# A change to a kernel

A Trainium2 kernel in raw Bass. Each change is traced through the code before it is run; then its result is given, and at the end why.

## The inputs

From the reference program:

~~~python
kernel_name = 'mk_metaformer_d1_conv_nchw256_r4_a75307'
~~~

The reference program's inputs, by name, type and shape:

~~~text
x: float32 [32, 64, 56, 56]
L0_conv_weight: float32 [64, 64, 3, 3]
L0_conv_gamma: float32 [64]
L0_conv_beta: float32 [64]
L0_ffn_Wr: float32 [64, 8]
L0_ffn_br: float32 [8]
L0_ffn_W1: float32 [8, 64, 64]
L0_ffn_b1: float32 [8, 64]
L0_ffn_g1: float32 [8, 64]
L0_ffn_be1: float32 [8, 64]
L0_ffn_m1: float32 [8, 64]
L0_ffn_v1: float32 [8, 64]
L0_ffn_W2: float32 [8, 64, 64]
L0_ffn_b2: float32 [8, 64]
L0_ffn_g2: float32 [8, 64]
L0_ffn_be2: float32 [8, 64]
L0_ffn_m2: float32 [8, 64]
L0_ffn_v2: float32 [8, 64]
L0_ffn_Wo: float32 [8, 64, 64]
L0_ffn_bo: float32 [8, 64]
~~~

## The kernel

This version passes the check below. Parts that the changes do not touch are left out, as marked.

~~~python
from contextlib import ExitStack
import concourse.bass as bass
from concourse import mybir
F32 = mybir.dt.float32
F32R = mybir.dt.float32r
F16 = mybir.dt.float16
BF16 = mybir.dt.bfloat16
I32 = mybir.dt.int32
ALU = mybir.AluOpType
ACT = mybir.ActivationFunctionType
AX = mybir.AxisListType
P = 128
B, C, H, W = 32, 64, 56, 56
E = 8
PAIRS = E // 2
RP = H // 2
KERNEL = 3
TAPS = KERNEL * KERNEL
GA = 4
KG = RP // GA
NA = KG * W
TWOS = B // 2
XRING = 2
SRING = 2
TILES = ((0, 0), (1, 1), (0, 1), (1, 0))
STEPS = 2
G = 4
BG = B // G
NG = BG * W
QUADS = E // 4
UNITS = G * QUADS
POINTS = 6
LN_EPS, BN1_EPS, BNF_EPS = 1e-5, 1e-5, 1e-3
EXP_MASK = 0x7F800000
SQRT2 = 2.0 ** 0.5
class Schedule:
    def __init__(self, t, x1, centre, power, var, root, square, inv, logits, gate, turn, wb):
        self.t, self.x1, self.centre, self.power = t, x1, centre, power
        self.var, self.root, self.square, self.inv = var, root, square, inv
        self.logits, self.gate, self.turn, self.wb = logits, gate, turn, wb
def metaformer_kernel(nc, x, cw, gamma, beta, Wr, br, W1, b1, g1, be1, m1, v1, W2, b2, g2, be2, m2, v2, Wo, bo, out):
    with ExitStack() as ctx:
        def sb(name, shape, dt, to=ctx):
            return to.enter_context(nc.sbuf_tensor(name, shape, dt))
        def sem(name):
            return ctx.enter_context(nc.semaphore(name))
        y = sb("y", [P, RP, B, W], F16)
        ident = sb("ident", [P, P], F32)
        ones64 = sb("ones64", [P, P], F32)
# ... lines 50 to 65 left out
        wT = sb("wT", [C, W], F32)
        bn = sb("bn", [P, 17], F32)
        SCALE, OFFSET, SW, OFFSET1 = bn[:, 0:1], bn[:, 1:2], bn[:, 2:3], bn[:, 16:17]
        gb = sb("gb", [P, 2], F32)
        fold = ExitStack()
        rows = sb("rows", [P, 4, E * C], F32, fold)
        cols = sb("cols", [P, 6, 2, PAIRS], F32, fold)
        wraw = sb("wraw", [P, E, C], F32, fold)
        w2raw = sb("w2raw", [P, PAIRS, C], F32, fold)
        c2sel = sb("c2sel", [P, PAIRS, 2, 2 * E], F32, fold)
        tmp = sb("tmp", [P, 2, E * C], F32, fold)
        fold.close()
        h = sb("h", [P, 2, 2, 2, NG], F32)
        v = sb("v", [P, 2, 2, 2, NG], F32)
        early = ExitStack()
        xa = sb("xa", [P, XRING, 2, GA, NA], F32, early)
        sgn = sb("sgn", [P, SRING, H + 2, W + 2], BF16, early)
        stats = sb("stats", [P, B, GA, 6], F32, early)
        cwt = sb("cwt", [P, C, 3, 3], F32, early)
        cwa = sb("cwa", [P, C * TAPS], F32, early)
        cwsign = sb("cwsign", [C, KERNEL, KERNEL, C], BF16, early)
        identb = sb("identb", [C, C], BF16, early)
        early.close()
        o = sb("o", [P, B, W], F32)
        t = sb("t", [P, G, NG], F32)
        xc = sb("xc", [P, 2, STEPS, 2, NG], F32)
        spread = sb("spread", [P, STEPS, 2, NG], F32)
        rs = sb("rs", [P, NG], F32)
        sq = sb("sq", [P, NG], F32)
        vareps = sb("vareps", [P, NG], F32)
        upper = sb("upper", [P, NG], F32)
        xin = sb("xin", [P, 2, B, W], F32)
        placed = sb("placed", [C, PAIRS * 2, W], F32)
        feat2 = sb("feat2", [P, 2, NG], F32)
        feat = sb("feat", [P, 2, W], F32)
        gate = sb("gate", [W, 2, E], F32)
        gate_e = sb("gate_e", [W, 2, E], F32)
        gate_s = sb("gate_s", [W, 2, 2], F32)
        wb = sb("wb", [P, 2, PAIRS, 2, W], F32)
        gconst = sb("gconst", [P, 2, W], F32)
        rs_rows = nc.dram_tensor("rs_rows", [2, 2, STEPS, 2, NG], F32).ap()
        gate_rows = nc.dram_tensor("gate_rows", [2, E, 2, W], F32).ap()
        ps = ctx.enter_context(nc.psum_tensor("ps", [P, 8, 512], F32))
        L1_BANKS, L2_BANKS, ACC_BANKS = 0, (2, 4), 6
        s_cw = sem("s_cw")
        s_ffn = sem("s_ffn")
        s_w2 = sem("s_w2")
        s_const = sem("s_const")
        s_zero = sem("s_zero")
        s_dve = sem("s_dve")
        f_pool = sem("f_pool")
        f_act = sem("f_act")
        f_dve = sem("f_dve")
        s_act = sem("s_act")
        s_pe = sem("s_pe")
        s_xa = [sem(f"s_xa{i}") for i in range(XRING)]
        a_centred = sem("a_centred")
        a_signed = sem("a_signed")
        a_conv = sem("a_conv")
        a_kept = sem("a_kept")
        a_stats = sem("a_stats")
        a_free = sem("a_free")
        s_centre = sem("s_centre")
        d_bn = sem("d_bn")
        s_bn = sem("s_bn")
        x_loaded = [sem(f"x_loaded{p}") for p in range(STEPS)]
        t_done = sem("t_done")
        x1_done = sem("x1_done")
        centre_done = sem("centre_done")
        xc_kept = sem("xc_kept")
        xc_done = sem("xc_done")
        var_done = sem("var_done")
        var_read = sem("var_read")
        root_steps = sem("root_steps")
        root_done = sem("root_done")
        rs_done = sem("rs_done")
        d_rs = sem("d_rs")
        rs_kept = sem("rs_kept")
        gates_kept = sem("gates_kept")
        wb_loaded = sem("wb_loaded")
        rb_loaded = [sem(f"rb_loaded{p}") for p in range(STEPS)]
        u_done = [sem(f"u_done{p}") for p in range(STEPS)]
        feat_done = sem("feat_done")
        logits_done = sem("logits_done")
        gate_sub = sem("gate_sub")
        gate_exp = sem("gate_exp")
        gate_done = sem("gate_done")
        logits_read = sem("logits_read")
        wT_full = sem("wT_full")
        wT_done = sem("wT_done")
        placed_done = sem("placed_done")
        wb_full = sem("wb_full")
        wb_done = sem("wb_done")
        g_full = sem("g_full")
        g_done = sem("g_done")
        x1g_done = sem("x1g_done")
        p_feat = sem("p_feat")
        d_gate = sem("d_gate")
        z1_full = [sem(f"z1_full{i}") for i in range(2)]
        h_done = [sem(f"h_done{i}") for i in range(2)]
        z2_full = [sem(f"z2_full{i}") for i in range(2)]
        v_done = [sem(f"v_done{i}") for i in range(2)]
        centre_free = sem("centre_free")
        logits_free = sem("logits_free")
        turn_free = sem("turn_free")
        wb_free = sem("wb_free")
        l1_free = sem("l1_free")
        l2_free = sem("l2_free")
        l3_free = sem("l3_free")
        l3_done = sem("l3_done")
        upper_done = sem("upper_done")
        out_done = sem("out_done")
        sum_done = sem("sum_done")
        stored = [sem(f"stored{g}") for g in range(G)]
        RING2 = 2
        A_BANKS, CONV_BANKS = (0, 2), (4, 6)
        N_CW, N_W2, N_FFN = 4, 3, 29
        def xa_slot(m):
            return m % XRING
        N_XA = 64
        FOLD_VAR = 3
        FOLD_ALL = 34
        HALVES = POINTS * UNITS
        STEADY = Schedule(
            t=(12, 15, 18, 21), x1=(20, 24, 26, 32), centre=(31, 43), power=(33, 45),
            var=52, root=54, square=56, inv=(58, 60), logits=85, gate=86, turn=89, wb=94)
        AHEAD = Schedule(
            t=(0, 0, 0, 0), x1=(0, 0, 0, 0), centre=(1, 2), power=(1, 2),
            var=3, root=3, square=3, inv=(3, 3), logits=5, gate=5, turn=5, wb=5)
        def places_at(when, h):
            return [g for g in range(len(when)) if when[g] == h]
        def body_of_chunks(chunk):
            for k in range(RP):
                chunk(k, k % 2, k == 0, min(RP - 1 - k, 2))
        def prep_point(prep, k, s, left, half):
            if left:
                prep(STEADY, k + 1, 1 - s, half + HALVES)
            if left > 1:
                prep(STEADY, k + 2, s, half)
        def prep_ahead(prep):
            for h in range(AHEAD.logits):
                prep(AHEAD, 0, 0, h)
        def prep_early(prep, first, end):
            for h in range(first, end):
                prep(STEADY, 1, 1, h)
        with nc.Block() as block:
            @block.sync
            def _(sp):
                for s in stored:
                    sp.sem_inc(s, 16)
                for h in range(2):
                    sp.dma_start(cwt[64 * h:64 * h + 64], cw).then_inc(s_cw, 16)
                    sp.dma_start(gb[64 * h:64 * h + 64, 0:1], gamma.rearrange("(c o) -> c o", o=1)).then_inc(s_cw, 16)
                def load_images(m):
                    if m >= XRING:
                        sp.wait_ge(a_centred, GA * (m - XRING) + GA)
                    for n in range(2):
                        for h in range(2):
                            xb = x[2 * m + (n ^ h), :, RP * h:RP * h + RP, :].rearrange("c k w -> c (k w)")
                            sp.dma_start(xa[64 * h:64 * h + 64, xa_slot(m), n].rearrange("p g e -> p (g e)"), xb).then_inc(s_xa[xa_slot(m)], 16)
                for m in range(TWOS):
                    load_images(m)
                def load_half(q, s, p):
                    images = slice(2 * BG * p, 2 * BG * p + 2 * BG)
                    for h in range(2):
                        sp.dma_start(xin[64 * h:64 * h + 64, s, images], x[images, :, RP * h + q, :].rearrange("b c w -> c b w")).then_inc(x_loaded[p], 16)
                sp.wait_ge(a_stats, 1)
                for q in range(2):
                    for p in range(STEPS):
                        if q:
                            sp.wait_ge(x_loaded[p], 32)
                        load_half(q, q, p)
                def spread_rs(q, s):
                    sp.wait_ge(rs_done, q + 1)
                    for h in range(2):
                        sp.dma_start(rs_rows[s, h].rearrange("p i n -> (p i) n"), rs[h:h + 97:32, :]).then_inc(rs_kept, 16)
                    sp.wait_ge(rs_kept, 32 * q + 32)
                    for p in range(STEPS):
                        for h in range(2):
                            sp.dma_start(spread[64 * h:64 * h + 64, p],
                                         rs_rows[s, h, p:p + 1].broadcast_to([C, 2, NG])).then_inc(rb_loaded[p], 16)
                def spread_gates(q, s):
                    sp.wait_ge(wT_done, q + 1)
                    for a in range(2):
                        sp.dma_start(gate_rows[s, :, a], wT[E * a:E * a + E, :]).then_inc(gates_kept, 16)
                    sp.wait_ge(gates_kept, 32 * q)
                    for hi in range(2):
                        sp.dma_start(wb[64 * hi:64 * hi + 64, s].rearrange("p n a w -> p (n a w)"),
                                     gate_rows[s, PAIRS * hi:PAIRS * hi + PAIRS].rearrange("(o n) a w -> o (n a w)", o=1).broadcast_to([C, NG])).then_inc(wb_loaded, 16)
                def store(k, g):
                    images = slice(BG * g, BG * g + BG)
                    sp.wait_ge(sum_done, G * k + g + 1)
                    for h in range(2):
                        sp.dma_start(out[images, :, RP * h + k, :].rearrange("b c w -> c b w"),
                                     o[64 * h:64 * h + 64, images]).then_inc(stored[g], 16)
                def chunk(k, s, first, left):
                    if left > 1:
                        sp.wait_ge(x1g_done, G * k + 2)
                        load_half(k + 2, s, 0)
                    if not first:
                        store(k - 1, G - 1)
                    if left > 1:
                        sp.wait_ge(x1g_done, G * k + G)
                        load_half(k + 2, s, 1)
                    if left:
                        spread_rs(k + 1, 1 - s)
                    for g in range(G - 2):
                        store(k, g)
                    if left:
                        spread_gates(k + 1, 1 - s)
                    store(k, G - 2)
                    if not left:
                        store(k, G - 1)
                spread_rs(0, 0)
                body_of_chunks(chunk)
                for s in stored:
                    sp.wait_ge(s, 32 * RP + 16)
            @block.gpsimd
            def _(pool):
                for s, n in (*((u, 1) for u in u_done), (feat_done, 1)):
                    pool.sem_inc(s, n)
                nc.gpsimd.memset(ident[:], 0.0).then_inc(s_const, 1)
                nc.gpsimd.memset(halves[:], 0.0).then_inc(s_const, 1)
                nc.gpsimd.memset(ones64[:], 0.0)
                nc.gpsimd.memset(var_ones[:], 0.0)
                pool.wait_ge(s_const, 2)
                nc.gpsimd.affine_select(out=ident[:], in_=ident[:], compare_op=ALU.not_equal, fill=1.0, base=0,
                                        pattern=[[-1, P]], channel_multiplier=1).then_inc(s_const, 1)
                for n, base in enumerate((0, C, -C)):
                    pool.wait_ge(s_const, 3 + n)
                    nc.gpsimd.affine_select(out=halves[:], in_=halves[:], compare_op=ALU.not_equal, fill=0.5, base=base,
                                            pattern=[[-1, P]], channel_multiplier=1).then_inc(s_const, 1)
                for h in range(2):
                    pool.wait_ge(s_const, 6 + h)
                    nc.gpsimd.memset(ones64[64 * h:64 * h + 64, 64 * h:64 * h + 64], 1.0 / C).then_inc(s_const, 1)
                for h in range(2):
                    pool.wait_ge(s_const, 8 + h)
                    nc.gpsimd.memset(var_ones[64 * h:64 * h + 64, h:h + 3:2], 1.0 / C).then_inc(s_const, 1)
                dma = pool.dma_start
                pool.wait_ge(a_centred, GA * 3)
                for i, vec in enumerate((g1, v1, g2, v2)):
                    dma(rows[:, i, :], vec.rearrange("(o e) h -> o (e h)", o=1).broadcast_to([P, E * C])).then_inc(s_ffn, 16)
                for i, vec in enumerate((g1, v1, b1, m1, be1)):
                    dma(cols[:, i, 0, :], vec.rearrange("(q two) h -> (two h) q", two=2), allow_slow_non_contiguous=True).then_inc(s_ffn, 16)
                for i, vec in enumerate((g2, v2, b2, m2, be2)):
                    for hi in range(2):
                        dma(cols[64 * hi:64 * hi + 64, i, 1, :], vec.rearrange("(t n) h -> t h n", t=2)[hi], allow_slow_non_contiguous=True).then_inc(s_ffn, 16)
                for hi in range(2):
                    dma(wraw[64 * hi:64 * hi + 64], W1.rearrange("e d h -> d e h")).then_inc(s_ffn, 16)
                    dma(wo[64 * hi:64 * hi + 64], Wo.rearrange("(t n) h c -> t h n c", t=2)[hi]).then_inc(s_ffn, 16)
                dma(gb[0:64, 1:2], beta.rearrange("(c o) -> c o", o=1)).then_inc(s_ffn, 16)
                dma(gb[64:128, 1:2], beta.rearrange("(c o) -> c o", o=1)).then_inc(s_ffn, 16)
                for hi in range(2):
                    dma(brb[:, hi, :], br.rearrange("(o e) -> o e", o=1).broadcast_to([W, E])).then_inc(s_ffn, 16)
                dma(w2raw[:], W2.rearrange("(q two) h k -> (two h) q k", two=2)).then_inc(s_w2, 16)
                pool.wait_ge(s_zero, 2)
                for hi in range(2):
                    dma(wr[64 * hi:64 * hi + 64, :], Wr).then_inc(s_ffn, 16)
                    dma(expert_const[E * hi:E * hi + E, 64 * hi:64 * hi + 64], bo).then_inc(s_w2, 16)
                T = nc.gpsimd
                count = [0]
                def step(ins):
                    count[0] += 1
                    ins.then_inc(f_pool, 1)
                    pool.wait_ge(f_pool, count[0])
                def inverse_root(var, first):
                    step(T.tensor_tensor(var, var, first, ALU.mult))
                    step(T.tensor_tensor(var, var, first, ALU.mult))
                    step(T.tensor_scalar(var, var, -0.5, 1.5, ALU.mult, ALU.add))
                    step(T.tensor_tensor(first, first, var, ALU.mult))
                def row(i):
                    return rows[:, i, :]
                def col(i):
                    return cols[:, i].rearrange("p a q -> p (a q)")
                pool.wait_ge(s_const, 10)
                pool.wait_ge(s_ffn, 16 * N_FFN)
                step(T.tensor_scalar(row(1), row(1), BNF_EPS, None, ALU.add))
                step(T.tensor_scalar(row(3), row(3), BNF_EPS, None, ALU.add))
                step(T.tensor_scalar(col(1), col(1), BNF_EPS, None, ALU.add))
                step(T.tensor_tensor(col(2), col(2), col(3), ALU.subtract))
                step(T.tensor_scalar(wr[:], wr[:], 1.0 / B, None, ALU.mult))
                pool.wait_ge(f_act, 6)
                inverse_root(row(1), tmp[:, 0, :])
                step(T.tensor_tensor(row(0), row(0), tmp[:, 0, :], ALU.mult))
                step(T.tensor_tensor(w1[:], wraw[:].rearrange("p e h -> p (e h)"), row(0), ALU.mult))
                inverse_root(col(1), col(5))
                step(T.tensor_tensor(col(1), col(5), col(0), ALU.mult))
                step(T.tensor_tensor(col(2), col(2), col(1), ALU.mult))
                step(T.tensor_tensor(bias[:].rearrange("p a q -> p (a q)"), col(2), col(4), ALU.add))
                step(T.tensor_scalar(negb2[:], bias[:, 1, :], -1.0, None, ALU.mult))
                for n in range(PAIRS):
                    for hi in range(2):
                        half = slice(64 * hi, 64 * hi + 64)
                        e = PAIRS * hi + n
                        step(T.tensor_copy(c2sel[half, n].rearrange("p a e -> p (a e)")[:, e:e + 3 * E + 1:3 * E],
                                           bias[half, 1, n:n + 1].broadcast_to([C, 2])))
                inverse_root(row(3), tmp[:, 1, :])
                step(T.tensor_tensor(row(2), row(2), tmp[:, 1, :], ALU.mult))
                pool.wait_ge(s_w2, 16 * N_W2)
                for hi in range(2):
                    half = slice(64 * hi, 64 * hi + 64)
                    step(T.tensor_tensor(w2[half], w2raw[half],
                                         row(2)[half].rearrange("p (q two k) -> p q two k", two=2, k=C)[:, :, hi, :], ALU.mult))
                def norm(q, s, p):
                    pool.wait_ge(rb_loaded[p], 32 * q + 32)
                    nc.gpsimd.tensor_tensor(xc[:, s, p], xc[:, s, p], spread[:, p], ALU.mult).then_inc(u_done[p], 1)
                FEAT_STEPS = 3
                def feature(q, s):
                    for p in range(STEPS):
                        pool.wait_ge(u_done[p], q + 2)
                    pool.wait_ge(logits_done, q + 1)
                    nc.gpsimd.tensor_tensor(feat2[:], xc[:, s, 0], xc[:, s, 1], ALU.add).then_inc(p_feat, 1)
                    for n, half in enumerate((NG // 2, NG // 4)):
                        pool.wait_ge(p_feat, FEAT_STEPS * q + n + 1)
                        nc.gpsimd.tensor_tensor(feat2[:, :, 0:half], feat2[:, :, 0:half], feat2[:, :, half:2 * half], ALU.add).then_inc(p_feat, 1)
                    pool.wait_ge(p_feat, FEAT_STEPS * q + FEAT_STEPS)
                    nc.gpsimd.tensor_tensor(feat[:], feat2[:, :, 0:W], feat2[:, :, W:2 * W], ALU.add).then_inc(feat_done, 1)
                def add_const(k, s, g):
                    if g == 0:
                        pool.wait_ge(g_done, k + 1)
                    pool.wait_ge(stored[g], 32 * k + 16)
                    images = slice(BG * g, BG * g + BG)
                    nc.gpsimd.tensor_tensor(o[:, images, :], xin[:, s, images, :], gconst[:, s:s + 1, :].broadcast_to([P, BG, W]),
                                            ALU.add).then_inc(x1g_done, 1)
                def add_upper(k, g):
                    pool.wait_ge(upper_done, G * k + g + 2)
                    pool.wait_ge(out_done, G * k + g + 2)
                    og = o[:, BG * g:BG * g + BG, :].rearrange("p b w -> p (b w)")
                    nc.gpsimd.tensor_tensor(og, og, upper[:], ALU.add).then_inc(sum_done, 1)
                def chunk(k, s, first, left):
                    for g in range(G - 1):
                        add_const(k, s, g)
                    if not first:
                        add_upper(k - 1, G - 1)
                    add_const(k, s, G - 1)
                    add_upper(k, 0)
                    if left:
                        for p in range(STEPS):
                            norm(k + 1, 1 - s, p)
                        feature(k + 1, 1 - s)
                    add_upper(k, 1)
                    add_upper(k, 2)
                    if not left:
                        add_upper(k, G - 1)
                for p in range(STEPS):
                    norm(0, 0, p)
                feature(0, 0)
                body_of_chunks(chunk)
            @block.tensor
            def _(pe):
                for s, n in ((z2_full[0], 1), (z2_full[1], 1), (l3_done, RING2), (logits_done, 1)):
                    pe.sem_inc(s, n)
                mm = nc.tensor.matmul
                pe.wait_ge(s_act, 2)
                for tap in range(TAPS):
                    for hi in range(2):
                        last = mm(ps[64 * hi:64 * hi + 64, CONV_BANKS[1] + tap // 8, C * (tap % 8):C * (tap % 8) + C], cwsign[:, tap // KERNEL, tap % KERNEL, :], identb[:],
                                  start=True, stop=True)
                last.then_inc(s_pe, 1)
                def centre_images(m, turn, slot, g):
                    if g == 0:
                        pe.wait_ge(s_xa[slot], N_XA * turn + N_XA)
                    pe.wait_ge(a_signed, GA * m + g + 1)
                    pe.sem_inc(a_free, 1)
                    for low, high in TILES:
                        rows_ = slice(64 * low, 64 * low + 64)
                        last = mm(ps[64 * high:64 * high + 64, A_BANKS[g % 2] + low, 0:NA], centre64[rows_, :],
                                  xa[rows_, slot, low ^ high, g, :], start=True, stop=True)
                    last.then_inc(a_centred, 1)
                def conv_images(m, slot, g):
                    if g == 0:
                        pe.wait_ge(a_signed, GA * m + GA + 2)
                    pe.wait_ge(a_kept, GA * m + g + 1)
                    pe.sem_inc(a_free, 1)
                    for tap in range(TAPS):
                        ky, kx = tap // KERNEL, tap % KERNEL
                        for low, high in TILES:
                            rows_ = slice(64 * low, 64 * low + 64)
                            top = RP * high + KG * g + ky
                            last = mm(ps[64 * high:64 * high + 64, CONV_BANKS[g % 2] + low, 0:NA], convw[rows_, tap, :],
                                      sgn[rows_, slot, top:top + KG, kx:kx + W], start=(tap == 0), stop=(tap == TAPS - 1))
                    last.then_inc(a_conv, 1)
                pe.wait_ge(s_centre, 1)
                for g in range(GA):
                    centre_images(0, 0, 0, g)
                pe.wait_ge(s_act, 3)
                with pe.Fori(0, TWOS // 2 - 1) as r:
                    for i in range(2):
                        for g in range(GA):
                            centre_images(2 * r + (i + 1), r + i, 1 - i, g)
                            conv_images(2 * r + i, i, g)
                for m in (TWOS - 2, TWOS - 1):
                    for g in range(GA):
                        if m + 1 < TWOS:
                            centre_images(m + 1, (m + 1) // 2, 1, g)
                        conv_images(m, m % 2, g)
                for n in range(2):
                    pe.wait_ge(a_stats, TWOS + 1 + 3 * n)
                    mm(ps[:, 0, n:n + 1], halves[:], bn[:, 4 + n:5 + n], start=True, stop=True).then_inc(s_pe, 1)
                def layer1(k, s, u, i):
                    unit, g, q = UNITS * k + u, u // QUADS, u % QUADS + QUADS * i
                    pe.wait_ge(u_done[g // 2], k + 2)
                    if i:
                        pe.wait_ge(h_done[0], unit + 1)
                    elif not (isinstance(k, int) and k == 0 and u == 0):
                        pe.wait_ge(h_done[1], unit)
                    pe.sem_inc(l1_free, 1)
                    for two in range(2):
                        for ab in range(2):
                            half = slice(64 * ab, 64 * ab + 64)
                            last = mm(ps[64 * two:64 * two + 64, L1_BANKS + ab, 0:NG], w1[half, P * q + C * two:P * q + C * two + C],
                                      xc[half, s, g // 2, ab ^ (g % 2), :], start=True, stop=True)
                    last.then_inc(z1_full[i], 1)
                def layer2(k, u, ab, first, left):
                    unit, Q = UNITS * k + u, u % QUADS
                    if ab == 0:
                        for i in range(2):
# ... lines 483 to 515 left out
                def prep(at, q, s, h):
                    Y, Z = L2_BANKS
# ... lines 518 to 538 left out
                    if h == at.logits:
# ... lines 540 to 551 left out
                        last.then_inc(logits_done, 1)
                    if h == at.turn:
                        pe.wait_ge(gate_done, q + 1)
                        if at is STEADY:
# ... lines 556 to 558 left out
                    if h == at.wb:
# ... lines 560 to 565 left out
                        if at is AHEAD:
                            for hi in range(2):
                                last = mm(ps[64 * hi:64 * hi + 64, Y + 1, 0:NG], to_half[:, hi, :], placed[:].rearrange("p a w -> p (a w)"),
                                          start=True, stop=True)
                            last.then_inc(wb_full, 1)
# ... lines 571 to 594 left out
                        prep_point(prep, k, s, left, POINTS * u + 5)
                    if not left:
                        for d in range(2):
                            layer3(k, UNITS - 1, d)
                prep_ahead(prep)
                pe.wait_ge(f_pool, FOLD_ALL)
                for a in range(2):
                    for n in range(PAIRS):
                        last = mm(ps[0:2 * E, ACC_BANKS, C * a:C * a + C], c2sel[:, n, a, :], wo[:, n, :], start=(n == 0), stop=(n == PAIRS - 1))
                last.then_inc(s_pe, 1)
                for i in range(2):
                    layer1(0, 0, 0, i)
                prep_early(prep, 0, HALVES)
                pe.wait_ge(f_dve, 1)
                prep(AHEAD, 0, 0, AHEAD.logits)
                body_of_chunks(chunk)
            @block.scalar
            def _(act):
                for s, n in ((a_signed, 2), (a_kept, 2), (upper_done, 1)):
                    act.sem_inc(s, n)
                A = nc.scalar.activation
                act.wait_ge(s_dve, 6)
                A(bn[:, 8:9], bn[:, 7:8], ACT.Sqrt, scale=1.0 / (C * TAPS - 1)).then_inc(s_act, 1)
                A(cwsign[:], cwt[0:64].rearrange("p ci ky kx -> p ky kx ci"), ACT.Sign).then_inc(s_act, 1)
                act.preload_act_table_set("natural_log_exp_and_others")
                act.wait_ge(s_pe, 1)
                A(convw[:, 0:8].rearrange("p t c -> p (t c)"), ps[:, CONV_BANKS[1], :], ACT.Copy)
                A(convw[:, 8], ps[:, CONV_BANKS[1] + 1, 0:C], ACT.Copy).then_inc(s_act, 1)
                def sign_images(m, g):
                    if g == 0 and m >= SRING:
                        act.wait_ge(a_conv, GA * (m - SRING) + GA)
                    act.wait_ge(a_centred, GA * m + g + 1)
                    rows_ = sgn[:, m % SRING, 1:H + 1, 1:W + 1].rearrange("p (two k) w -> p two k w", two=2)
                    A(rows_[:, :, KG * g:KG * g + KG, :], ps[:, A_BANKS[g % 2]:A_BANKS[g % 2] + 2, 0:NA].rearrange("p a (k w) -> p a k w", w=W),
                      ACT.Sign).then_inc(a_signed, 1)
                def keep_images(m, g):
                    act.wait_ge(a_conv, GA * m + g + 1)
                    A(y[:, KG * g:KG * g + KG, 2 * m:2 * m + 2, :].rearrange("p k b w -> p b k w"),
                      ps[:, CONV_BANKS[g % 2]:CONV_BANKS[g % 2] + 2, 0:NA].rearrange("p b (k w) -> p b k w", w=W), ACT.Copy).then_inc(a_kept, 1)
                def fold_roots():
                    act.wait_ge(f_pool, FOLD_VAR)
                    count = 0
                    for var, first in ((rows[:, 1, :], tmp[:, 0, :]), (cols[:, 1], cols[:, 5]), (rows[:, 3, :], tmp[:, 1, :])):
                        A(first, var, ACT.Ln).then_inc(f_act, 1)
                        act.wait_ge(f_act, count + 1)
                        A(first, first, ACT.Exp, scale=-0.5).then_inc(f_act, 1)
                        count += 2
                act.wait_ge(s_zero, 2)
                for g in range(GA):
                    sign_images(0, g)
                for m in range(TWOS):
                    for g in range(GA):
                        if m + 1 < TWOS:
                            sign_images(m + 1, g)
                        keep_images(m, g)
                    if m == TWOS // 2:
                        fold_roots()
                act.preload_act_table_set("sqrt_and_others")
                act.wait_ge(a_stats, TWOS + 5)
                A(bn[:, 11:12], bn[:, 10:11], ACT.Sqrt).then_inc(s_act, 1)
                act.preload_act_table_set("natural_log_exp_and_others")
                def layer1_out(k, u, i):
                    unit, q = UNITS * k + u, u % QUADS + QUADS * i
                    act.wait_ge(z1_full[i], unit + 1)
                    if not (isinstance(k, int) and k == 0 and u == 0):
                        act.wait_ge(z2_full[1], unit)
                    A(h[:, u % 2, i], ps[:, L1_BANKS:L1_BANKS + 2, 0:NG], ACT.Relu, bias=bias[:, 0, q:q + 1]).then_inc(h_done[i], 1)
                def take_upper(k, g):
                    act.wait_ge(l3_done, UNITS * k + QUADS * g + QUADS + RING2)
                    if not (isinstance(k, int) and k == 0 and g == 0):
                        act.wait_ge(sum_done, G * k + g)
                    A(upper[:], ps[:, ACC_BANKS + 1, 0:NG], ACT.Copy).then_inc(upper_done, 1)
                def prep(at, q, s, h):
                    Y, Z = L2_BANKS
                    if h == at.gate:
                        act.wait_ge(gate_sub, q + 1)
                        A(gate_e[:], gate[:], ACT.Exp).then_inc(gate_exp, 1)
                    for p in places_at(at.centre, h):
                        act.wait_ge(centre_done, STEPS * q + p + 1)
                        A(xc[:, s, p], ps[:, Z:Z + 2, 0:NG], ACT.Copy).then_inc(xc_kept, 1)
                    for p in places_at(at.power, h):
                        act.wait_ge(xc_kept, STEPS * q + p + 1)
                        act.wait_ge(u_done[p], q + 1)
                        A(spread[:, p], xc[:, s, p], ACT.Square).then_inc(xc_done, 1)
                    for g in places_at(at.t, h):
                        act.wait_ge(x1_done, G * q + g + 1)
                        yq = y[:, q, BG * g:BG * g + BG, :] if isinstance(q, int) else \
                            y[:, bass.ds(q, 1), BG * g:BG * g + BG, :].rearrange("p o b w -> p (o b) w")
                        A(t[:, g].rearrange("p (b w) -> p b w", w=W), yq, ACT.Relu, bias=OFFSET1, scale=SCALE).then_inc(t_done, 1)
                    if h == at.var:
                        act.wait_ge(var_done, q + 1)
                        A(rs[:], ps[:, Y, 0:NG], ACT.Ln, bias=LN_EPS).then_inc(root_steps, 1)
                        A(vareps[:], ps[:, Y, 0:NG], ACT.Copy, bias=LN_EPS).then_inc(var_read, 1)
                    if h == at.root:
                        act.wait_ge(root_steps, 2 * q + 1)
                        A(rs[:], rs[:], ACT.Exp, scale=-0.5).then_inc(root_steps, 1)
                    if h == at.square:
                        act.wait_ge(root_steps, 2 * q + 2)
                        A(sq[:], rs[:], ACT.Square).then_inc(root_done, 1)
                    if h == at.turn:
                        act.wait_ge(wT_full, q + 1)
                        if at is AHEAD:
                            act.wait_ge(placed_done, q + 1)
                        A(wT[0:2 * E, :], ps[0:2 * E, Y, 0:W], ACT.Copy).then_inc(wT_done, 1)
                    if h == at.wb:
                        if at is AHEAD:
                            act.wait_ge(wb_full, 1)
                            A(wb[:, s].rearrange("p a b w -> p (a b w)"), ps[:, Y + 1, 0:NG], ACT.Copy).then_inc(wb_done, 1)
                        act.wait_ge(g_full, q + 1)
                        A(gconst[:, s, :], ps[:, Y, 0:W], ACT.Copy, bias=-1.0).then_inc(g_done, 1)
                def chunk(k, s, first, left):
# ... lines 706 to 727 left out
            def _(dve):
                V = nc.vector
# ... lines 730 to 737 left out
                def step(ins):
                    count[0] += 1
                    ins.then_inc(s_dve, 1)
                    dve.wait_ge(s_dve, count[0])
# ... lines 742 to 753 left out
                step(V.tensor_tensor(to_half4[:, 0, :], to_half4[:, 0, :], to_half4[:, 1, :], ALU.add))
                for hi in range(2):
                    V.tensor_copy(to_half[:, hi, :], to_half4[:, 0, hi:hi + 1].broadcast_to([C, C]))
                V.tensor_tensor(own_place[:].rearrange("p n a -> p a n"), places[:, :, 0, :], places[:, :, 1, :], ALU.add)
                for hi in range(2):
                    half = slice(64 * hi, 64 * hi + 64)
                    last = V.tensor_tensor(centre64[half, :], ident[half, half], ones64[half, half], ALU.subtract)
                last.then_inc(s_centre, 1)
                def image_stats(m, g):
                    dve.wait_ge(a_kept, GA * m + g + 3)
                    for b in range(2 * m, 2 * m + 2):
                        last = V.bn_stats(stats[:, b, g, :], y[:, KG * g:KG * g + KG, b, :])
                    if g == GA - 1:
                        last.then_inc(a_stats, 1)
                step(V.scalar_tensor_tensor(out=cwa[:], in0=cflat, scalar=-1.0, in1=cflat, op0=ALU.mult, op1=ALU.max))
# ... lines 769 to 772 left out
                step(V.tensor_scalar(SW.bitcast(I32), bn[:, 9:10].bitcast(I32), EXP_MASK, None, ALU.bitwise_and))
                for m in range(TWOS):
                    for g in range(GA):
                        image_stats(m, g)
                mean, var = bn[:, 12:13], bn[:, 13:14]
                dve.wait_ge(a_stats, TWOS)
                V.bn_aggr(bn[:, 4:6], stats[:].rearrange("p b g s -> p (b g s)")).then_inc(a_stats, 1)
                dve.wait_ge(s_pe, 2)
                V.tensor_copy(mean, ps[:, 0, 0:1]).then_inc(a_stats, 1)
                dve.wait_ge(a_stats, TWOS + 2)
                V.tensor_tensor(bn[:, 14:15], bn[:, 4:5], mean, ALU.subtract).then_inc(a_stats, 1)
                dve.wait_ge(a_stats, TWOS + 3)
                V.scalar_tensor_tensor(out=bn[:, 5:6], in0=bn[:, 14:15], scalar=bn[:, 14:15], in1=bn[:, 5:6],
                                       op0=ALU.mult, op1=ALU.add).then_inc(a_stats, 1)
# ... lines 787 to 820 left out
                def add_out(k, g):
                    dve.wait_ge(l3_done, UNITS * k + QUADS * g + QUADS + RING2)
                    dve.wait_ge(x1g_done, G * k + g + 1)
                    og = o[:, BG * g:BG * g + BG, :].rearrange("p b w -> p (b w)")
                    V.tensor_tensor(og, ps[:, ACC_BANKS, 0:NG], og, ALU.add).then_inc(out_done, 1)
                GATE_STEPS, RS_STEPS = 4, 2
                def prep(at, q, s, h):
                    Y, Z = L2_BANKS
# ... lines 829 to 852 left out
                    if h == at.gate:
# ... lines 854 to 862 left out
                        V.tensor_tensor(gate_w[0:W, 0:2 * E].rearrange("p (a e) -> p a e", a=2), gate_e[:],
                                        gate_s[:, :, 1:2].broadcast_to([W, 2, E]), ALU.mult).then_inc(gate_done, 1)
                    if h == at.turn and at is AHEAD:
                        dve.wait_ge(wT_full, q + 1)
                        V.tensor_tensor(placed[:], ps[0:C, Y:Y + 1, 0:W].broadcast_to([C, 2 * PAIRS, W]),
# ... lines 868 to 888 left out
_INS = ["x", "L0_conv_weight", "L0_conv_gamma", "L0_conv_beta", "L0_ffn_Wr", "L0_ffn_br", "L0_ffn_W1", "L0_ffn_b1",
        "L0_ffn_g1", "L0_ffn_be1", "L0_ffn_m1", "L0_ffn_v1", "L0_ffn_W2", "L0_ffn_b2", "L0_ffn_g2", "L0_ffn_be2",
        "L0_ffn_m2", "L0_ffn_v2", "L0_ffn_Wo", "L0_ffn_bo"]
def kernel(**inputs):
# ... lines 893 to 897 left out
    for name in _INS:
        a = _np.ascontiguousarray(inputs[name])
        arrays[f"in_{name}"] = a
        args.append(nc.dram_tensor(f"in_{name}", a.shape, mybir.dt.from_np(a.dtype), kind="ExternalInput").ap())
    args.append(nc.dram_tensor("out", (B, C, H, W), F32, kind="ExternalOutput").ap())
# ... lines 903 to 906 left out
~~~

## The check

Each version is built for the chip and then run in the instruction-level simulator with its race detector on. The run must end, and the outputs must be finite and agree with the reference within bounds. A version can fail by a data race, a semaphore race, a deadlock, NaN or inf, wrong values, a read of memory that it has not written, or a refusal by the build. The simulator fills memory that was never written with NaN and refuses most reads of bytes that still belong to an earlier tile. The race detector takes semaphore waits and drains, with what follows from them, as order. Queue order serves between TensorE's matmuls and transposes, except in the row-tile case below; on another engine it does not order a compute instruction's write after an earlier compute instruction's read, whatever the distance. It also counts as data races, when nothing orders them, two engines on one PSUM bank and 32-partition quadrant, reads included; two matmuls from different row tiles of one tiling mode into one bank and quadrant; and two Pool instructions in which different Q7 cores both read or both write the same 16 partitions, the cores being counted from each operand's start partition. A wait on an engine's compute instruction covers its earlier compute instructions. Most reads of SBUF or PSUM bytes last written under another tensor's name are refused, padding included.

## Change 1, to the kernel above

~~~diff
--- before.py
+++ after.py
@@ -118,7 +118,7 @@
         f_dve = sem("f_dve")
         s_act = sem("s_act")
         s_pe = sem("s_pe")
-        s_xa = [sem(f"s_xa{i}") for i in range(XRING)]
+        s_xa = [[sem(f"s_xa{i}_{j}") for j in range(2)] for i in range(XRING)]
         a_centred = sem("a_centred")
         a_signed = sem("a_signed")
         a_conv = sem("a_conv")
@@ -217,12 +217,17 @@
                     sp.dma_start(cwt[64 * h:64 * h + 64], cw).then_inc(s_cw, 16)
                     sp.dma_start(gb[64 * h:64 * h + 64, 0:1], gamma.rearrange("(c o) -> c o", o=1)).then_inc(s_cw, 16)
                 def load_images(m):
-                    if m >= XRING:
-                        sp.wait_ge(a_centred, GA * (m - XRING) + GA)
-                    for n in range(2):
-                        for h in range(2):
-                            xb = x[2 * m + (n ^ h), :, RP * h:RP * h + RP, :].rearrange("c k w -> c (k w)")
-                            sp.dma_start(xa[64 * h:64 * h + 64, xa_slot(m), n].rearrange("p g e -> p (g e)"), xb).then_inc(s_xa[xa_slot(m)], 16)
+                    for j in range(2):
+                        if m >= XRING:
+                            sp.wait_ge(a_centred, GA * (m - XRING) + GA // 2 * j + GA // 2)
+                        for n in range(2):
+                            for h in range(2):
+                                top = RP * h + RP // 2 * j
+                                xb = x[2 * m + (n ^ h), :, top:top + RP // 2, :].rearrange("c k w -> c (k w)")
+                                sp.dma_start(xa[64 * h:64 * h + 64, xa_slot(m), n, GA // 2 * j:GA // 2 * j + GA // 2].rearrange("p g e -> p (g e)"),
+                                             xb).then_inc(s_xa[xa_slot(m)][j], 16)
+                for m in range(TWOS):
+                    load_images(m)
                 for m in range(TWOS):
                     load_images(m)
                 def load_half(q, s, p):
@@ -302,8 +307,10 @@
                     pool.wait_ge(s_const, 8 + h)
                     nc.gpsimd.memset(var_ones[64 * h:64 * h + 64, h:h + 3:2], 1.0 / C).then_inc(s_const, 1)
                 dma = pool.dma_start
-                pool.wait_ge(a_centred, GA * 3)
+                def behind(m):
+                    pool.wait_ge(a_centred, GA * m + GA)
                 for i, vec in enumerate((g1, v1, g2, v2)):
+                    behind(2 + i)
                     dma(rows[:, i, :], vec.rearrange("(o e) h -> o (e h)", o=1).broadcast_to([P, E * C])).then_inc(s_ffn, 16)
                 for i, vec in enumerate((g1, v1, b1, m1, be1)):
                     dma(cols[:, i, 0, :], vec.rearrange("(q two) h -> (two h) q", two=2), allow_slow_non_contiguous=True).then_inc(s_ffn, 16)
@@ -311,12 +318,14 @@
                     for hi in range(2):
                         dma(cols[64 * hi:64 * hi + 64, i, 1, :], vec.rearrange("(t n) h -> t h n", t=2)[hi], allow_slow_non_contiguous=True).then_inc(s_ffn, 16)
                 for hi in range(2):
+                    behind(6 + hi)
                     dma(wraw[64 * hi:64 * hi + 64], W1.rearrange("e d h -> d e h")).then_inc(s_ffn, 16)
                     dma(wo[64 * hi:64 * hi + 64], Wo.rearrange("(t n) h c -> t h n c", t=2)[hi]).then_inc(s_ffn, 16)
                 dma(gb[0:64, 1:2], beta.rearrange("(c o) -> c o", o=1)).then_inc(s_ffn, 16)
                 dma(gb[64:128, 1:2], beta.rearrange("(c o) -> c o", o=1)).then_inc(s_ffn, 16)
                 for hi in range(2):
                     dma(brb[:, hi, :], br.rearrange("(o e) -> o e", o=1).broadcast_to([W, E])).then_inc(s_ffn, 16)
+                behind(8)
                 dma(w2raw[:], W2.rearrange("(q two) h k -> (two h) q k", two=2)).then_inc(s_w2, 16)
                 pool.wait_ge(s_zero, 2)
                 for hi in range(2):
@@ -423,8 +432,8 @@
                                   start=True, stop=True)
                 last.then_inc(s_pe, 1)
                 def centre_images(m, turn, slot, g):
-                    if g == 0:
-                        pe.wait_ge(s_xa[slot], N_XA * turn + N_XA)
+                    if g % (GA // 2) == 0:
+                        pe.wait_ge(s_xa[slot][g // (GA // 2)], N_XA * turn + N_XA)
                     pe.wait_ge(a_signed, GA * m + g + 1)
                     pe.sem_inc(a_free, 1)
                     for low, high in TILES:
@@ -647,7 +656,7 @@
                         if m + 1 < TWOS:
                             sign_images(m + 1, g)
                         keep_images(m, g)
-                    if m == TWOS // 2:
+                    if m == TWOS - 5:
                         fold_roots()
                 act.preload_act_table_set("sqrt_and_others")
                 act.wait_ge(a_stats, TWOS + 5)
~~~

### Trace

1. The hunks in order.
- `s_xa` turns from a list of two semaphores into a 2 by 2 list indexed by slot and half; two more semaphores.
- `load_images(m)` is split into halves j = 0, 1. Each half waits on `a_centred`, makes four DMAs into two of the four groups of `xa[.., slot, n]`, and increments `s_xa[slot][j]`.
- Just after the function the diff adds `for m in range(TWOS):` / `load_images(m)`, above the same two lines kept as context.
- Pool: `wait_ge(a_centred, GA * 3)` becomes `behind(m)` calls with m = 2..5, 6, 7, 8, placed before the FFN loads.
- TensorE: `centre_images` waits on `s_xa` at g = 0 and g = 2 rather than at g = 0 alone.
- ScalarE: `fold_roots()` moves from m = 8 to m = 11.

2. Shapes of the half loads. RP = 28, KG = 7, NA = 392. `top = RP * h + RP // 2 * j` gives 0, 14, 28, 42. Each source is 14 rows of 56, so 784 elements per channel. The destination `GA // 2 * j:GA // 2 * j + GA // 2` is groups 0–1 or 2–3, 2 x 392 = 784 per partition. They agree, and the two halves together cover rows 0..27 in order. Each half makes 2 x 2 DMAs of 16, so 64 per visit, which is N_XA = 64. The count per half fits the wait in `centre_images` for one pass of loads.

3. Do the half waits protect the ring within one pass? For m = 2, j = 0 waits for a_centred >= 2, so groups 0 and 1 of image pair 0 are centred; j = 1 waits for 4. For m = 9, slot 1, the waits are 30 and 32: pair 7 owns increments 29..32. For m = 15 they are 54 and 56, and pair 13 owns 53..56. `last.then_inc(a_centred, 1)` sits on the last matmul of the group, and matmuls complete in program order, so the reads of `xa[.., slot, low ^ high, g, :]` are over. A single pass is sound.

4. TensorE side. `centre_images(0, 0, 0, g)` waits for 64 on `s_xa[0][0]` at g = 0 and on `s_xa[0][1]` at g = 2. In the loop at r = 6, `centre_images(2 * r + (i + 1), r + i, 1 - i, g)` gives pair 13 (turn 6, slot 1) and pair 14 (turn 7, slot 0), which waits for 512. The tail gives pair 15, `(m + 1) // 2` = 7, slot 1, also 512. Eight visits to a slot half give exactly 8 x 64 = 512 in one pass.

5. How many passes are there? The added loop and the kept loop both stand at the body level of the sync block, one after the other. So `load_images` runs for m = 0..15 and then again for m = 0..15. The total per `s_xa` semaphore becomes 1024, while no wait exceeds 512. The question is whether the second pass can touch a slot still in use.

6. At the end of the first pass the sync queue issues: m = 14, j = 0 after a_centred >= 50; j = 1 after 52; m = 15, j = 0 after 54; j = 1 after 56. The next instruction is the second-pass `load_images(0)`. The guard `if m >= XRING:` is false for m = 0, so there is no wait. It issues DMAs into `xa[.., 0, n]`, groups 0–1 and then 2–3, the bytes that pair 14 occupies.

7. What orders these writes after pair 14's own loads? The sync engine has not waited on `s_xa` anywhere. The newest thing it knows is a_centred >= 56, the end of pair 13. Pair 14's centring waits on `s_xa[0]` and raises a_centred to 57..60, which sync never waits for before that point. The Trainium skill's page on DMA states that two DMAs through the same engine or queue are not ordered; only a wait on the completion semaphore is. So the two writes of slot 0 are unordered.

8. Is the read of pair 14 ordered? The four matmuls of group g read `xa[rows_, slot, low ^ high, g, :]` with slot 0 after `wait_ge(s_xa[0][..], 512)`. The second-pass write of images 0 and 1 into those bytes has no wait on a_centred 57..60, so the TensorE read and the DMA write are unordered as well. Second-pass m = 1 does the same in slot 1 against pair 15. For m = 2 the wait is a_centred >= 2 and for m = 15 it is 56, all met long before, so none of the second-pass waits orders anything after pairs 14 and 15.

9. The semaphore side: second-pass DMAs for m = 0 increment `s_xa[0][0]` while TensorE may still stand on the wait for 512. Increments of the second pass could then help meet that wait. This is a semaphore race too, but it comes from the completion increments of the same DMAs whose writes already conflict with pair 14. Should the overwritten bytes be centred, the values for pair 14 or 15 would also be wrong, depending on timing.

10. Could it hang instead? Every second-pass wait is at most 56 on a_centred, which rises to 64 without help from sync once pairs 14 and 15 are loaded. `sp.wait_ge(a_stats, 1)` then follows as before. The queue goes on.

11. Pool waits. `behind(8)` is a_centred >= 36, reached by TensorE, ScalarE and VectorE work that does not need the FFN loads before m = 11. `fold_roots` waits for `f_pool` >= 3, which needs `s_ffn` at 16 x 29; ScalarE reaches it after `keep_images(11, ..)`, later than pair 8's centring. No cycle. The lines of `fold` storage end at 16064 bytes (rows 8192, cols 192, wraw 2048, w2raw 1024, c2sel 512, tmp 4096), and h plus v over it take 28672, so `xa` does not share bytes with the FFN loads that now come later.

12. Weighing: the split itself holds. The doubled load loop makes unguarded DMA writes into `xa` slots 0 and 1 against pair 14's and 15's loads and their TensorE reads. That lack of order holds on every schedule, and the memory conflict precedes the completion increments that make the semaphore race. The forecast is a data race on `xa`. Left-out lines do not bear on this.

Verdict before the run: it fails with a data race (chance of passing: 3 in 100).

### Result

The version failed with a data race.

~~~text
RaceCondition: Single-core race (core 0)
WRITE(xa) without proper synchronization with prior op READ(xa) which is PE instruction #2115, but this WRITE is only synchronized with PE instructions through #2078. The current op is SDMA packets on HWDGE queue of SP (qSPDynamicHW) engines 0,1,2,3,4,5,6,7,8,9,10,11,12,13,14,15 (#132 on engine 0).
Prior Instruction I-2672 :  PE Matmult out=[dt.float32@ps_set:[[4096, 64], [1, 392]]] in=[dt.float32@xa_set:[[6272, 64], [1, 392]], dt.float32@centre64_set:[[64, 64], [1, 64]]] start_tensor_calc=True stop_tensor_calc=True tile_size=(64, 64) tile_position=(0, 0) 
Current Instruction I-216 :  SP DMACopy out=[dt.float32@xa_set:[[6272, 64], [1, 784]]] in=[dt.float32@in_x_set:[[3136, 64], [1, 784]]] queue=qSPDynamicHW mode=Copy oob_is_err=True cce_op=AluOpType.bypass single_packet=False ant_dge_precooked=False  update:S[s_xa0_0]+=16
~~~

## Trying a fix

Steps 5 to 8 found it. The message's WRITE(xa), SP DMACopy I-216 updating `s_xa0_0`, is the repeated pass reaching slot 0; the unordered READ(xa) is PE Matmult I-2672 (PE #2115, synchronized only through #2078). The repair is to drop the added loop and keep the half loads.

~~~diff
--- before.py
+++ after.py
@@ -227,6 +227,4 @@
                                 sp.dma_start(xa[64 * h:64 * h + 64, xa_slot(m), n, GA // 2 * j:GA // 2 * j + GA // 2].rearrange("p g e -> p (g e)"),
                                              xb).then_inc(s_xa[xa_slot(m)][j], 16)
-                for m in range(TWOS):
-                    load_images(m)
                 for m in range(TWOS):
                     load_images(m)
~~~

One pass leaves eight visits of 64 per half semaphore, exactly the 512 that TensorE last waits for. Each reload waits for the matmuls that read its half, and these follow the wait on that half's earlier loads. The remaining risk is a fault hidden by the stop, in the delayed Pool loads or the later `fold_roots()`. Pool needs only `a_centred` at 36, reached before ScalarE blocks at m = 11, so no cycle appears. Chance of passing: 95 in 100.

The patched version passed the check.

The run confirms that with the loop run once no race is left on `xa`, and that the half waits, the `behind` calls and the moved `fold_roots()` pass the check together; none of them was tested alone, and the patched version was not run on a chip. The patch cures the fault and gives up no part of the split or of any overlap.

## Why change 1 failed

The deciding rule is the checker's: semaphore waits and drains, with what follows from them, give order. Nothing of that kind stands between the repeated loads and pair 14's reads. Before the change `load_images` ran once per m, so the wait was skipped only for m = 0 and 1, when the slots were empty.

A chip is exposed too. The Trainium skill's DMA page says that sharing a queue does not make an earlier DMA finish its write before a later one, and that with two in-flight DMAs on one semaphore a wait can pass before the earlier one has landed. Pair 14 could be centred from the wrong images (not run on a chip).

The trace in hindsight. Steps 5 to 8 decided it, and they hold. The semaphore fault of step 9 follows from the same doubled loads; the patched version, with 512 increments per slot half instead of 1024, does not have it. Its pass also settles, for the checker, the questions of steps 3, 4 and 11 on the half waits, `behind` and the moved `fold_roots`.

To carry over. When a change rewrites a loader whose first ring visits skip the wait, count how many times the loader loop runs: a second pass meets full slots with no guard, and its later waits, if their counts start again from the loop index, were already met during the first pass.
